# A change to a kernel

A Trainium2 kernel in raw Bass. Each change is traced through the code before it is run; then its result is given, and at the end why.

## The inputs

The reference program's inputs, by name, type and shape:

~~~text
x: float32 [64, 128, 256]
ctx_1024: float32 [64, 128, 256]
L0_xattn_Wq: float32 [256, 256]
L0_xattn_bq: float32 [256]
L0_xattn_Wk: float32 [256, 256]
L0_xattn_bk: float32 [256]
L0_xattn_Wv: float32 [256, 256]
L0_xattn_bv: float32 [256]
L0_xattn_Wo: float32 [256, 256]
L0_xattn_bo: float32 [256]
L0_ffn_kernel_router_DE: float32 [256, 8]
L0_ffn_kernel_gating_EDF: float32 [8, 256, 512]
L0_ffn_kernel_up_EDF: float32 [8, 256, 512]
L0_ffn_kernel_down_EFD: float32 [8, 512, 256]
~~~

## The kernel

This version passes the check below. Parts that the changes do not touch are left out, as marked.

~~~python
from contextlib import ExitStack
import concourse.bass as bass
from concourse import mybir
P = 128
SEQS, TOK, D = 64, 128, 256
HEADS, DK = 16, 16
EXPERTS, F = 8, 512
GROUP = 4
GROUPS = SEQS // GROUP
DC = D // P
FC = F // P
QUADS = HEADS // 4
TOKENS = SEQS * TOK
REGION = TOKENS + P
USED_TILES = 2 * TOKENS // P + EXPERTS - 1
TILES = USED_TILES
STEPS, REST = divmod(TILES - 1, 4)
assert TILES % 2 == 1
TABLE = TILES + 1
SPARE_TILES = TABLE - 2 * TOKENS // P
SPARE = EXPERTS * REGION
SORTED_ROWS = SPARE + SPARE_TILES * P
EPS = 1e-5
WEIGHTS, RANKS, TOKEN, ROW = D, D + 2, D + 4, D + 5
# ... lines 25 to 34 stand in the diff
    def done(self, instruction):
        self.n += 1
        instruction.then_inc(self.sem, 1)
    def wait(self):
        self.eng.wait_ge(self.sem, self.base + self.n)
    def then(self, instruction):
        self.done(instruction)
        self.wait()
def moe_attention(nc, x, ctxT, wq, bq, wk, bk, wv, bv, wo, bo, router, gating, up, down, out):
    fp32, bf16 = mybir.dt.float32, mybir.dt.bfloat16
    u32, i32 = mybir.dt.uint32, mybir.dt.int32
    ACT, ALU, AX = mybir.ActivationFunctionType, mybir.AluOpType, mybir.AxisListType
    with ExitStack() as ctx:
        def sb(name, shape, dt=fp32):
            return ctx.enter_context(nc.sbuf_tensor(name, shape, dt))
        def sem(name):
            return ctx.enter_context(nc.semaphore(name))
        sorted_x = nc.dram_tensor("sorted_x", (SORTED_ROWS, ROW), fp32, kind="Internal").ap()
        wq_sb, wk_sb, wv_sb = (sb(n, [P, DC, D]) for n in ("wq_sb", "wk_sb", "wv_sb"))
        wo_sb = sb("wo_sb", [P, DC, D])
        wr_sb = sb("wr_sb", [P, DC, 32])
        bq_sb, bk_sb, bv_sb = (sb(n, [P, DC]) for n in ("bq_sb", "bk_sb", "bv_sb"))
        bo_sb = sb("bo_sb", [P, D])
        gate_sb = sb("gate_sb", [P, EXPERTS * DC * F])
        up_sb = sb("up_sb", [P, EXPERTS * DC * F])
        down_sb = sb("down_sb", [P, EXPERTS * FC * D])
        ident = sb("ident", [P, P])
        before = sb("before", [P, P], bf16)
        ones = sb("ones", [P, P], bf16)
        ones_f = sb("ones_f", [P, P])
        pair_rows = sb("pair_rows", [P, 2])
        strip_rows = sb("strip_rows", [P, 4])
        minus_half = sb("minus_half", [P, GROUP])
        region_base = sb("region_base", [P, EXPERTS])
        first_rank = sb("first_rank", [P, EXPERTS])
        blank = sb("blank", [P, ROW])
        x_sb = sb("x_sb", [P, GROUP, D])
        x_bo = sb("x_bo", [P, 2, GROUP, D])
        ctxT_sb = sb("ctxT_sb", [P, 2, DC, GROUP * TOK])
        stats, stats2 = (sb(n, [P, GROUP, 6]) for n in ("stats", "stats2"))
        mean_var, mean_var2 = (sb(n, [P, GROUP, 2]) for n in ("mean_var", "mean_var2"))
        var_eps, var_eps2, rstd, rstd2, shift1, shift2 = (
            sb(n, [P, GROUP]) for n in ("var_eps", "var_eps2", "rstd", "rstd2", "shift1", "shift2"))
        xn = sb("xn", [P, GROUP, D])
        xnT = sb("xnT", [P, DC, GROUP * TOK])
        qT, kT = (sb(n, [P, 2, DC, GROUP * TOK]) for n in ("qT", "kT"))
        blocks = sb("blocks", [P, 2, 2, DC, 2 * TOK])
        v_aug = sb("v_aug", [P, 2, HEADS, 32])
        row_max = sb("row_max", [P, P])
        lower = sb("lower", [P, 4, TOK])
        probs = sb("probs", [P, STRIPS, 4, TOK])
        attT = sb("attT", [P, QUADS * TOK])
# ... lines 87 to 91 left out
        xn2T = sb("xn2T", [P, DC, GROUP * TOK])
# ... lines 93 to 96 left out
        logitsT = sb("logitsT", [P, TOK])
# ... lines 98 to 107 left out
        n_tiles = sb("n_tiles", [P, EXPERTS])
        tiles_to = sb("tiles_to", [P, EXPERTS])
        done_to = sb("done_to", [P, EXPERTS])
        done = sb("done", [P, EXPERTS + 1])
        per_tile = sb("per_tile", [P, EXPERTS])
        flat_x = x_sb[:].rearrange("p s d -> p (s d)")
        edges = flat_x[:, D * 2:D * 2 + EXPERTS * (TOKENS // P)].rearrange("p (e m) -> p e m", e=EXPERTS)
# ... lines 115 to 140 left out
        s_x, s_ctx, s_xbo = sem("x_loaded"), sem("ctx_loaded"), sem("x_bo_ready")
        s_kb, s_qb = sem("key_blocks_ready"), sem("query_blocks_ready")
        s_res, s_scat, s_pad = (sem(n) for n in ("resid_stored", "rows_written", "pads_written"))
        s_zero, s_masks, s_const, s_rows = (sem(n) for n in ("zeroed", "masks_ready", "consts_ready", "row_masks_ready"))
        s_ln, s_rstd, s_shift1, s_norm = (sem(n) for n in ("ln1_steps", "rstd_ready", "ln1_shift_ready", "x_normed"))
# ... lines 146 to 154 left out
        s_stats2, s_ln2, s_rstd2, s_shift2, s_norm2 = (sem(n) for n in ("x1_stats_ready", "ln2_steps", "rstd2_ready", "ln2_shift_ready", "x1_normed"))
# ... lines 156 to 159 left out
        s_count, s_table = sem("counts_ready"), sem("table_steps")
# ... lines 161 to 175 left out
        def wait(eng, semaphore, value):
            if not isinstance(value, int) or value > 0:
                eng.wait_ge(semaphore, value)
# ... lines 179 to 190 left out
        def _(sp):
            def load_x(g):
                sp.dma_start(x_sb[:], x[bass.ds(g * GROUP, GROUP)].rearrange("s t d -> t s d")).then_inc(s_x, 16)
            def load_ctx(g, u):
                sp.dma_start(ctxT_sb[:, u], ctxT[:, bass.ds(g * GROUP * TOK, GROUP * TOK)].rearrange(
# ... lines 196 to 207 left out
            sp.wait_ge(s_norm, 1)
            sp.wait_ge(s_xbo, 1)
# ... lines 210 to 213 left out
            def stage_a(g, u, core, prev, far, expert):
                if prev:
                    wait(sp, s_x1, g * GROUP)
                    sp.dma_start(out[bass.ds((g - 1) * GROUP * TOK, GROUP * TOK)].rearrange("(s t) d -> t s d", t=TOK),
                                 x1[:]).then_inc(s_res, 16)
                if far:
                    wait(sp, s_norm, g + 2)
                    wait(sp, s_xbo, g + 2)
# ... lines 222 to 234 left out
            sp.wait_ge(s_table, EARLY_STEPS)
            sp.wait_ge(s_scat, BLANKS * 16 + EARLY_GROUPS * 2 * GROUP * 16)
# ... lines 237 to 249 left out
            for tt in range(2 * PEELED):
# ... lines 251 to 253 left out
            sp.wait_ge(s_table, TABLE_STEPS)
            sp.wait_ge(s_scat, BLANKS * 16 + GROUPS * 2 * GROUP * 16)
            sp.wait_ge(s_pad, EXPERTS * 16)
            with sp.Fori(2 * PEELED, (TILES - 1) // 2) as tt:
                next_tiles(tt)
        @block.gpsimd
        def _(pool):
            nc.gpsimd.memset(wr_sb[:], 0.0).then_inc(s_zero, 1)
            nc.gpsimd.memset(ident[:], 0.0).then_inc(s_zero, 1)
            nc.gpsimd.memset(before[:], 1.0).then_inc(s_zero, 1)
            nc.gpsimd.memset(v_aug[:], 0.0).then_inc(s_zero, 1)
            pool.wait_ge(s_zero, 4)
            nc.gpsimd.affine_select(out=ident[:], in_=ident[:], compare_op=ALU.not_equal, fill=1.0, base=0,
                                    pattern=[[-1, P]], channel_multiplier=1).then_inc(s_masks, 1)
            nc.gpsimd.affine_select(out=before[:], in_=before[:], compare_op=ALU.is_gt, fill=0.0, base=0,
                                    pattern=[[1, P]], channel_multiplier=-1).then_inc(s_masks, 1)
            nc.gpsimd.memset(v_aug[:, :, :, DK:DK + 1], 1.0).then_inc(s_masks, 1)
            nc.gpsimd.memset(minus_half[:], -0.5).then_inc(s_const, 1)
            nc.gpsimd.memset(ones[:], 1.0).then_inc(s_const, 1)
            nc.gpsimd.memset(ones_f[:], 1.0).then_inc(s_const, 1)
            nc.gpsimd.memset(row_max[:], 0.0).then_inc(s_const, 1)
            nc.gpsimd.memset(blank[:, 0:TOKEN], 0.0).then_inc(s_const, 1)
            nc.gpsimd.memset(seen[:], 0.0).then_inc(s_const, 1)
            nc.gpsimd.memset(done[:], 0.0)
            small = dict(allow_small_or_imprecise_dtypes=True)
            nc.gpsimd.iota(region_base[:], pattern=[[REGION, EXPERTS]], base=0, channel_multiplier=0, **small).then_inc(s_const, 1)
            nc.gpsimd.iota(first_rank[:], pattern=[[-1, EXPERTS]], base=EXPERTS, channel_multiplier=0, **small).then_inc(s_const, 1)
            nc.gpsimd.iota(lane[:], pattern=[[0, 1]], base=0, channel_multiplier=1, **small).then_inc(s_const, 1)
            nc.gpsimd.iota(tile_no[:], pattern=[[1, TABLE]], base=0, channel_multiplier=0, **small).then_inc(s_const, 1)
            nc.gpsimd.iota(blank[:, TOKEN:ROW], pattern=[[0, 1]], base=TOKENS, channel_multiplier=1, **small).then_inc(s_const, 1)
            nc.gpsimd.iota(xn2[:, :, :, TOKEN], pattern=[[GROUP * TOK, 2], [TOK, GROUP]], base=-2 * GROUP * TOK,
                           channel_multiplier=1, **small).then_inc(s_const, 1)
            pool.wait_ge(s_const, 12)
            def place_blocks(o, src, u, b, signal):
                nc.gpsimd.tensor_tensor(
                    blocks[:, o, b % 2].rearrange("p c (a t) -> p c a t", t=TOK),
                    src[:, u, :, b * TOK:(b + 1) * TOK].unsqueeze(2).broadcast_to([P, DC, 2, TOK]),
                    pair_rows[:].unsqueeze(1).unsqueeze(3).broadcast_to([P, DC, 2, TOK]), ALU.mult).then_inc(signal, 1)
            def place_keys(g, u, b):
                wait(pool, s_piece_c, g * 4 + 2)
                wait(pool, s_score, g * GROUP + b - 1)
                place_blocks(0, kT, u, b, s_kb)
            def place_queries(g, u, b):
                wait(pool, s_piece_c, g * 4 + 4)
                wait(pool, s_scoreT, g * GROUP + b - 1)
                place_blocks(1, qT, u, b, s_qb)
            def root(g):
# ... lines 301 to 307 stand in the diff
                if not isinstance(g, int) or g > 1:
                    wait(pool, s_x1, (g - 1) * GROUP)
                nc.gpsimd.tensor_tensor(x_bo[:, u], x_sb[:], bo_sb[:].unsqueeze(1).broadcast_to([P, GROUP, D]),
                                        ALU.add).then_inc(s_xbo, 1)
            def write_rows(g, u, half):
                wait(pool, s_route, g * ROUTE_STEPS + ROUTE_STEPS)
                pool.nop(nofuse=True)
                for i in range(GROUP * half, GROUP * half + GROUP):
                    pool.indirect_dma_start(
                        out=sorted_x[:, :], out_offset=bass.IndirectOffsetOnAxis(ap=slots_now[:, i:i + 1], axis=0),
# ... lines 318 to 327 stand in the diff
                            place_queries(g, u, b + 1)
                    elif nxt:
                        place_keys(g + 1, 1 - u, 0)
# ... lines 331 to 336 stand in the diff
                        if prev:
                            root2(g - 1)
                        if nxt:
                            keep_x(g + 1, 1 - u)
            root(0)
            pool.wait_ge(s_rows, 3)
            place_keys(0, 0, 0)
            pool.wait_ge(s_bias_out, 1)
            keep_x(0, 0)
            place_queries(0, 0, 0)
            root(1)
            for i in range(SPARE_TILES):
                pool.dma_start(sorted_x[SPARE + i * P:SPARE + (i + 1) * P, :], blank[:]).then_inc(s_scat, 16)
            pool.dma_start(out[TOKENS:TOKENS + P, :], blank[:, 0:D]).then_inc(s_scat, 16)
            run_stage_a(pool, stage_a)
            pool.wait_ge(s_res, (GROUPS - 1) * 16)
            pool.wait_ge(s_scat, BLANKS * 16)
            def add_tile(t, u, v):
                pool.wait_ge(s_y, t + 1)
                pool.nop(nofuse=True)
                pool.indirect_dma_start(
                    out=out[:, :], out_offset=bass.IndirectOffsetOnAxis(ap=token[:, v, :], axis=0),
                    in_=ys[:, u, :], in_offset=None, compute_op=ALU.add).then_inc(s_acc, 16)
            def add_tiles(tt, n):
                for v in range(n):
                    t = tt * 4 + v + 1
                    pool.wait_ge(s_acc, t * 16)
                    add_tile(t, (v + 1) % 2, (v + 1) % 4)
            def write_pads(half):
                pool.wait_ge(s_table, PADS_MADE)
                for e in range(4 * half, 4 * half + 4):
                    pool.indirect_dma_start(
                        out=sorted_x[:, :], out_offset=bass.IndirectOffsetOnAxis(ap=pad_rows[:, e:e + 1], axis=0),
                        in_=blank[:], in_offset=None).then_inc(s_pad, 16)
            def behind_tile(t):
                if t in (0, 1):
                    write_rows(GROUPS - 3, 1, t)
                if t == 5:
                    root2(GROUPS - 1)
# ... lines 376 to 383 left out
            for tt in range(PEELED):
# ... lines 385 to 390 left out
            with pool.Fori(PEELED, STEPS) as tt:
# ... lines 392 to 395 left out
        def _(pe):
# ... lines 397 to 400 left out
            def norm_swapped(g, c, bank):
                wait(pe, s_norm, g + 1)
# ... lines 403 to 411 left out
            def values(u, b):
                t = b * TOK
                product(work[:, 1, 0:D], [(ctxT_sb[:, u, c, t:t + TOK], wv_sb[:, c, :]) for c in range(DC)]).then_inc(s_v, 1)
            def strip(j):
                return slice(32 * j, 32 * j + 32)
            def scores(g, u, b):
# ... lines 418 to 421 left out
                for c in range(DC):
                    for j in range(STRIPS):
                        last = nc.tensor.matmul(score[:, j, c * 2 * TOK:(c + 1) * 2 * TOK],
                                                qT[strip(j), u, c, b * TOK:(b + 1) * TOK], blocks[strip(j), 0, b % 2, c, :],
# ... lines 426 to 430 left out
            def scores_swapped(i, u, b):
                wait(pe, s_qb, i + 1)
                for c in range(DC):
                    for j in range(STRIPS):
                        nc.tensor.matmul(score[:, j, c * 2 * TOK:(c + 1) * 2 * TOK],
                                         kT[strip(j), u, c, b * TOK:(b + 1) * TOK], blocks[strip(j), 1, b % 2, c, :],
# ... lines 437 to 443 left out
            def attend(i, slot):
# ... lines 445 to 447 left out
                for j in range(STRIPS):
                    for h in range(4):
                        last = nc.tensor.matmul(att[32 * h:32 * h + 32, j * TOK:(j + 1) * TOK],
# ... lines 451 to 455 left out
            def swap_back(i):
                wait(pe, s_attT, i + 1)
                wait(pe, s_attnT, i)
                for q in range(QUADS):
                    last = nc.tensor.transpose(work[:, 1, q * TOK:(q + 1) * TOK], attT[:, q * TOK:(q + 1) * TOK], ident[:])
# ... lines 461 to 476 left out
            def route_logits(g):
                wait(pe, s_n2Tc, g * 2 + 2)
                for c in range(DC):
                    for b in range(GROUP):
                        last = nc.tensor.matmul(att[32 * b:32 * b + 32, 0:TOK], wr_sb[:, c, :],
                                                xn2T[:, c, b * TOK:(b + 1) * TOK], start=(c == 0), stop=(c == DC - 1))
# ... lines 483 to 494 left out
            def stage_a(g, u, core, prev, prev2, prev3, nxt, far):
                for b in range(GROUP):
                    i = g * GROUP + b
                    one, two = (core if b > 0 else prev), (core if b > 1 else prev)
# ... lines 499 to 501 left out
                    if b == 1 and prev2:
                        wait(pe, s_logitTc, g - 1)
                    if b == 2 and prev2:
                        wait(pe, s_route, (g - 2) * ROUTE_STEPS + SHIFTED)
                    if b == 3 and prev2:
                        wait(pe, s_route, (g - 2) * ROUTE_STEPS + PLACES_READ)
                    if b == 0 and not nxt:
                        wait(pe, s_table, 1)
                    if one:
                        attend(i - 1, (b + 1) % 2)
                    if two:
# ... lines 513 to 515 left out
                    if nxt:
# ... lines 517 to 521 left out
                    if core:
                        if b == 0 and prev2:
                            wait(pe, s_n2Tc, (g - 1) * 2)
                        if b in (1, 2) and nxt:
                            wait(pe, s_xt1c, (g + 1) * 2 + b)
                        if b == 3 and prev:
# ... lines 528 to 533 left out
                    if b == 0 and prev2:
                        route_logits(g - 2)
                    if b == 3 and nxt and not far:
                        count_chosen(att[:, 0:EXPERTS], 1)
                    if b == 1 and prev2:
                        swap_logits(g - 2)
                    if (core if b < 3 else nxt):
# ... lines 541 to 543 left out
                    if two:
                        if nxt:
# ... lines 546 to 549 left out
                    if b < 2 and nxt:
                        norm_swapped(g + 1, b, swap)
                    if b >= 2 and prev:
                        x1_swapped(g - 1, 1 - u, b - 2, swap)
                    if b == 2 and prev2:
# ... lines 555 to 569 left out
            pe.wait_ge(s_const, 12)
# ... lines 571 to 601 left out
            last = SEQS - 1
            def behind_tile(t):
# ... lines 604 to 617 left out
                if t == 8:
                    wait(pe, s_x1, SEQS)
# ... lines 620 to 634 left out
            pe.wait_ge(s_table, EARLY_STEPS)
# ... lines 636 to 653 left out
            for tt in range(PEELED):
                expert_tiles(tt, 4)
            pe.wait_ge(s_table, TABLE_STEPS)
            with pe.Fori(PEELED, STEPS) as tt:
# ... lines 658 to 661 left out
        def _(act):
# ... lines 663 to 668 left out
            def first_norm(g, pieces):
                wait(act, s_shift1, g + 1)
                wait(act, s_xt1, g * 2)
                normalise(xn, x_sb, rstd, shift1, pieces, s_norm)
# ... lines 673 to 683 left out
            def copy_logitsT(g):
                wait(act, s_logitT, g + 1)
                nc.scalar.activation(logitsT[:], att[:, 0:TOK], ACT.Copy).then_inc(s_logitTc, 1)
# ... lines 687 to 714 left out
            def stage_a(g, u, core, prev, prev2, prev3, nxt, far):
                for b in range(GROUP):
                    i = g * GROUP + b
                    one, two = (core if b > 0 else prev), (core if b > 1 else prev)
                    if one:
                        copy_attT(i - 1)
                    if two:
                        copy_attnT(i - 2)
                    if b == 2 and prev2:
                        router_exp(g - 2)
                    if b == 3 and prev2:
                        gap_exp(g - 2)
                    for half in ((0, 1), (2, 3)):
                        if b == 0 and nxt:
                            first_norm(g + 1, half)
                        if b == 2 and prev:
                            second_norm(g - 1, 1 - u, half)
                        if half[0] == 0 and nxt:
# ... lines 733 to 735 left out
                    if b == 0 and prev2:
                        copy_logitsT(g - 2)
                    if (core if b < 3 else nxt):
                        copy_values(i + 1, (b + 1) % 2)
                    if b < 2 and nxt:
                        copy_normed(g + 1, b, swap[:])
                    if b >= 2 and prev:
# ... lines 743 to 768 left out
            def behind_tile(t):
                if t == 0:
                    copy_attnT(SEQS - 2)
                if t == 4:
                    copy_attnT(SEQS - 1)
# ... lines 774 to 789 left out
            act.wait_ge(s_table, EARLY_STEPS)
            hold(0, 0)
            copy_attT(SEQS - 1)
            silu(0, 0)
            hold(1, 1)
            behind_tile(0)
            def expert_tiles(tt, n):
                for v in range(n):
                    t, u = tt * 4 + v + 1, (1 + v) % 2
                    silu(t, u)
                    act.wait_ge(s_up, t)
                    hold(t + 1, 1 - u)
                    if isinstance(t, int):
                        behind_tile(t)
            for tt in range(PEELED):
                expert_tiles(tt, 4)
            act.wait_ge(s_table, TABLE_STEPS)
            with act.Fori(PEELED, STEPS) as tt:
                expert_tiles(tt, 4)
            expert_tiles(STEPS, REST)
        @block.vector
        def _(dve):
            def over_experts(col):
                return col.unsqueeze(2).broadcast_to([P, GROUP, EXPERTS])
            def over_group(row):
                return row[:].unsqueeze(1).broadcast_to([P, GROUP, EXPERTS])
            def first_stats(g, seqs):
                if 0 in seqs:
                    wait(dve, s_x, g * 16 + 16)
                for b in seqs:
                    last = nc.vector.bn_stats(stats[:, b, :], x_sb[:, b, :])
                if 3 in seqs:
                    steps = Steps(dve, s_ln, g * LN_STEPS)
                    steps.then(last)
                    dve.nop(nofuse=True)
                    for b in range(GROUP):
                        last = nc.vector.bn_aggr(mean_var[:, b, :], stats[:, b, :])
                    steps.then(last)
                    steps.done(nc.vector.tensor_scalar(var_eps[:], mean_var[:, :, 1], EPS, None, ALU.add))
# ... lines 829 to 842 stand in the diff
            def row_maxes(i):
                wait(dve, s_score, i + 1)
                wait(dve, s_maxT, i)
                for j in range(0, STRIPS, 2):
                    last = nc.vector.reduce_max(
                        row_max[:, 32 * j:32 * j + 64].rearrange("p (j r) -> p j r", r=32)[:, :, 0:4],
                        score[:, j:j + 2, :].rearrange("p j (h t) -> p j h t", t=TOK), AX.X)
                last.then_inc(s_max, 1)
            def lower_by_max(i):
                wait(dve, s_maxT, i + 1)
                wait(dve, s_scoreT, i)
                nc.vector.tensor_tensor(lower[:], swap[:, 0:TOK].unsqueeze(1).broadcast_to([P, 4, TOK]),
                                        strip_rows[:].unsqueeze(2).broadcast_to([P, 4, TOK]), ALU.mult).then_inc(s_lower, 1)
            def divide_by_sums(i, slot):
                heads = work[:, 1, :].rearrange("p (h r) -> p h r", r=32)
                wait(dve, s_back, i + 1)
                nc.vector.reciprocal(inv_sum[:], heads[:, :, DK]).then_inc(s_inv, 1)
                wait(dve, s_fwd, i - 1)
                wait(dve, s_inv, i + 1)
                nc.vector.tensor_tensor(attn[:, slot].rearrange("p (h r) -> p h r", r=DK), heads[:, :, 0:DK],
                                        inv_sum[:].unsqueeze(2).broadcast_to([P, HEADS, DK]), ALU.mult).then_inc(s_attn, 1)
# ... lines 864 to 871 stand in the diff
                raw = att[:, 0:GROUP * 32].rearrange("p (s e) -> p s e", e=32)[:, :, 0:EXPERTS]
                steps.then(nc.vector.reduce_max(best[:], raw, AX.X))
                steps.done(nc.vector.tensor_tensor(logits[:], raw, over_experts(best[:]), ALU.subtract))
                assert steps.n == SHIFTED
            def route_first(g, u):
                steps = Steps(dve, s_route, g * ROUTE_STEPS, SHIFTED)
                steps.wait()
                steps.then(nc.vector.scalar_tensor_tensor(tied[:], logits[:], 0.0, over_group(first_rank), ALU.is_equal, ALU.mult))
                steps.then(nc.vector.reduce_max(xn2[:, u, :, RANKS], tied[:], AX.X))
                steps.then(nc.vector.tensor_tensor(picks[:, 0], tied[:], over_experts(xn2[:, u, :, RANKS]), ALU.is_equal))
                return steps
            def route_second(g, u, steps):
                wait(dve, s_lexp, g + 1)
                steps.done(nc.vector.scalar_tensor_tensor(rest[:], picks[:, 0], -2.0, prob[:], ALU.mult, ALU.add))
                steps.then(nc.vector.reduce_sum(total[:], prob[:], AX.X))
                steps.done(nc.vector.reduce_max(second[:], rest[:], AX.X))
                steps.then(nc.vector.reciprocal(share[:], total[:]))
                steps.then(nc.vector.tensor_tensor(tied[:], rest[:], over_experts(second[:]), ALU.is_equal))
                steps.then(nc.vector.tensor_tensor(tied[:], tied[:], over_group(first_rank), ALU.mult))
                steps.then(nc.vector.reduce_max(xn2[:, u, :, RANKS + 1], tied[:], AX.X))
                steps.then(nc.vector.tensor_tensor(picks[:, 1], tied[:], over_experts(xn2[:, u, :, RANKS + 1]), ALU.is_equal))
                steps.done(nc.vector.tensor_tensor(chosen[:], picks[:, 0], picks[:, 1], ALU.add))
                assert steps.n == CHOSEN, steps.n
                steps.wait()
                steps.done(nc.vector.reduce_sum(newly[:], chosen[:].rearrange("p s e -> p e s"), AX.X))
                steps.done(nc.vector.scalar_tensor_tensor(gap[:], second[:], 1.0, share[:], ALU.subtract, ALU.mult))
                assert steps.n == GAP
            def route_read_places(g):
                steps = Steps(dve, s_route, g * ROUTE_STEPS, GAP)
                wait(dve, s_place, g + 1)
                steps.wait()
                steps.done(nc.vector.tensor_tensor(seen[:], seen[:], newly[:], ALU.add))
                steps.done(nc.vector.tensor_tensor(place[:], att[:, 0:GROUP * EXPERTS].rearrange("p (s e) -> p s e", e=EXPERTS),
                                                   over_group(region_base), ALU.add))
                assert steps.n == PLACES_READ, steps.n
            def route_rows(g, u):
                steps = Steps(dve, s_route, g * ROUTE_STEPS, PLACES_READ)
                wait(dve, s_gexp, g + 1)
                w1, w2 = (xn2[:, u, :, WEIGHTS + k] for k in range(2))
                steps.done(nc.vector.tensor_scalar(total[:], gap[:], 1.0, None, ALU.add))
                steps.wait()
                steps.done(nc.vector.tensor_tensor(picked[:], picks[:], place[:].unsqueeze(1).broadcast_to([P, 2, GROUP, EXPERTS]),
                                                   ALU.mult))
                steps.then(nc.vector.reciprocal(w1, total[:]))
                steps.done(nc.vector.tensor_tensor(w2, gap[:], w1, ALU.mult))
                steps.then(nc.vector.reduce_sum(slot_f[:], picked[:].rearrange("p k s e -> p (k s) e"), AX.X))
                steps.done(nc.vector.tensor_scalar(xn2[:, u, :, TOKEN], xn2[:, u, :, TOKEN], float(2 * GROUP * TOK), None, ALU.add))
                if not isinstance(g, int) or g > 0:
                    wait(dve, s_scat, BLANKS * 16 + g * 2 * GROUP * 16)
                steps.done(nc.vector.tensor_copy(slots_now[:], slot_f[:]))
                assert steps.n == ROUTE_STEPS, steps.n
            m = TOKENS // P
            def table_room(rooms, n):
                past, past_tiles = (r[:, 0:n * EXPERTS].rearrange("p (a b) -> p a b", b=EXPERTS) for r in rooms)
                over = rooms[1][:, 0:EXPERTS * m].rearrange("p (e m) -> p e m", e=EXPERTS)
                return past, past_tiles, over
# ... lines 928 to 936 stand in the diff
                steps.then(nc.vector.tensor_tensor(past, tiles_to[:].unsqueeze(1).broadcast_to(shape),
                                                   tile_no[:, 0:n].unsqueeze(2).broadcast_to(shape), ALU.is_le))
                steps.then(nc.vector.reduce_sum(expert_f[:, 0:n], past, AX.X))
            def tiles_skipped(steps, past, past_tiles, each, n):
                steps.then(nc.vector.tensor_tensor(past_tiles, past, each[:].unsqueeze(1).broadcast_to([P, n, EXPERTS]), ALU.mult))
                steps.then(nc.vector.reduce_sum(skipped[:, 0:n], past_tiles, AX.X))
                steps.then(nc.vector.tensor_tensor(row_f[:, 0:n], tile_no[:, 0:n], skipped[:, 0:n], ALU.subtract))
            def write_table(steps, first, n):
                steps.then(nc.vector.tensor_scalar(skipped[:, 0:n], expert_f[:, 0:n], float(REGION), None, ALU.mult))
                steps.then(nc.vector.scalar_tensor_tensor(row_f[:, 0:n], row_f[:, 0:n], float(P), skipped[:, 0:n], ALU.mult, ALU.add))
                steps.then(nc.vector.tensor_copy(row_table[:, first:first + n], row_f[0:1, 0:n]))
                if first:
                    steps.then(nc.vector.tensor_scalar(expert_f[:, 0:n], expert_f[:, 0:n], float(EXPERTS - 1), None, ALU.min))
                steps.then(nc.vector.tensor_copy(expert_table[:, first:first + n], expert_f[0:1, 0:n]))
                steps.then(nc.vector.tensor_scalar(tile_rank[:, first:first + n], expert_f[:, 0:n], -1.0, float(EXPERTS),
                                                   ALU.mult, ALU.add))
            def early_table(part):
                past, past_tiles, over = table_room(early_rooms, EARLY)
                if part == 0:
                    steps = Steps(dve, s_table)
                    dve.wait_ge(s_count, 1)
                    steps.then(nc.vector.tensor_scalar(count[:], att[:, 0:EXPERTS], float(1 - P), None, ALU.add))
                if part == 1:
                    steps = Steps(dve, s_table, 0, 1)
                    dve.wait_ge(s_const, 13)
# ... lines 962 to 980 stand in the diff
                past, past_tiles, over = table_room(late_rooms, LATE)
                if part == 0:
                    steps = Steps(dve, s_table, EARLY_STEPS)
                    dve.wait_ge(s_count, 2)
                    steps.then(nc.vector.tensor_scalar(count[:], att[:, 0:EXPERTS], 0.0, None, ALU.add))
                    steps.then(nc.vector.scalar_tensor_tensor(pad_f[:], count[:], lane[:, 0:1], region_base[:], ALU.add, ALU.add))
                    steps.then(nc.vector.tensor_copy(pad_rows[:], pad_f[:]))
                    assert steps.base + steps.n == PADS_MADE
                    count_tiles(steps, over)
# ... lines 990 to 996 stand in the diff
                    steps = Steps(dve, s_table, EARLY_STEPS, 16)
                    experts_of_tiles(steps, past, LATE)
                    tiles_skipped(steps, past, past_tiles, per_tile, LATE)
                    steps.then(nc.vector.tensor_scalar(row_f[:, 0:LATE], row_f[:, 0:LATE], done[:, 0:1], None, ALU.add))
                if part == 3:
                    steps = Steps(dve, s_table, EARLY_STEPS, 22)
                    write_table(steps, EARLY, LATE)
                    assert steps.base + steps.n == TABLE_STEPS, steps.n
            def stage_a(g, u, core, prev, prev2, prev3, nxt, far):
                for b in range(GROUP):
                    i = g * GROUP + b
# ... lines 1008 to 1031 stand in the diff
                        if b > 1 and prev:
# ... lines 1033 to 1042 stand in the diff
                        first_shift(g + 2)
                    if b == 3 and nxt and not far:
                        early_table(0)
            first_stats(0, range(GROUP))
            first_shift(0)
            dve.wait_ge(s_masks, 1)
            by_row = ident[:].rearrange("p (j a r) -> p a j r", j=STRIPS, a=2)
            nc.vector.reduce_sum(pair_rows[:], by_row, AX.XY).then_inc(s_rows, 1)
            nc.vector.reduce_sum(strip_rows[:], ident[:].rearrange("p (j r) -> p r j", r=32)[:, 0:4, :], AX.X).then_inc(s_rows, 1)
            dve.wait_ge(s_rows, 2)
            nc.vector.tensor_scalar(strip_rows[:], strip_rows[:], -1.0, None, ALU.mult).then_inc(s_rows, 1)
            dve.wait_ge(s_bv, 16)
            nc.vector.tensor_copy(bv_rep, bv_sb[:].unsqueeze(2).broadcast_to([P, DC, P])).then_inc(s_bv_rep, 1)
            dve.wait_ge(s_bo, 16)
            dve.wait_ge(s_bvo, 1)
            nc.vector.tensor_tensor(bo_sb[:], work[:, 0, 0:D], bo_sb[:], ALU.add).then_inc(s_bias_out, 1)
            first_stats(1, range(GROUP))
            first_shift(1)
            dve.wait_ge(s_const, 12)
            dve.wait_ge(s_rows, 3)
            run_stage_a(dve, stage_a)
            def copy_tileT(t, u):
                dve.wait_ge(s_xt, t + 1)
                nc.vector.tensor_copy(xsT[:, u, :], swap[:, 0:DC * P]).then_inc(s_xtc, 1)
            def fuse(t, u):
                dve.wait_ge(s_silu, t + 1)
                dve.wait_ge(s_up, t + 1)
                nc.vector.tensor_tensor(fusedT[:, u, :], gatedT[:, u, :], score[:, 2 + u, :], ALU.mult).then_inc(s_fuse, 1)
            def read_rows_ends(t, u, v, loads):
                dve.wait_ge(s_xs[u], loads * 16)
                nc.vector.scalar_tensor_tensor(pair[:], xs[:, u, RANKS:RANKS + 2], tile_rank[:, bass.ds(t, 1)],
                                               xs[:, u, WEIGHTS:WEIGHTS + 2], ALU.is_equal, ALU.mult).then_inc(s_pair, 1)
                nc.vector.tensor_copy(token[:, v, :], xs[:, u, TOKEN:ROW])
                dve.wait_ge(s_pair, t + 1)
                nc.vector.reduce_sum(weight[:, v, :], pair[:], AX.X).then_inc(s_meta, 1)
            def copy_y(t, u, v):
                dve.wait_ge(s_down, t + 1)
                nc.vector.tensor_scalar(ys[:, u, :], work[:, 0, 0:D], weight[:, v, :], None, ALU.mult).then_inc(s_y, 1)
            routing = {}
            def behind_tile(t):
                if t == 0:
                    route_rows(GROUPS - 3, 1)
# ... lines 1085 to 1094 stand in the diff
                if t == 7:
                    route_second(GROUPS - 2, 0, routing[0])
                if t == 9:
                    route_read_places(GROUPS - 2)
                if t == 10:
                    route_rows(GROUPS - 2, 0)
                if t == 12:
                    route_shift(GROUPS - 1)
                    routing[1] = route_first(GROUPS - 1, 1)
                if t == 13:
                    route_second(GROUPS - 1, 1, routing[1])
                if t == 15:
                    route_read_places(GROUPS - 1)
                if t == 16:
                    route_rows(GROUPS - 1, 1)
                if 17 <= t < 21:
                    late_table(t - 17)
            copy_tileT(0, 0)
            read_rows_ends(0, 0, 0, 1)
            copy_tileT(1, 1)
            dve.wait_ge(s_meta, 1)
            read_rows_ends(1, 1, 1, 1)
            fuse(0, 0)
            behind_tile(0)
            def expert_tiles(tt, first, n):
                for v in range(n):
                    t, u = tt * 4 + v + 1, (1 + v) % 2
                    fuse(t, u)
                    copy_tileT(t + 1, 1 - u)
                    dve.wait_ge(s_meta, t + 1)
                    if not first or v > 1:
                        dve.wait_ge(s_acc, (t - 2) * 16)
                    read_rows_ends(t + 1, 1 - u, (v + 2) % 4, tt * 2 + v // 2 + 2)
                    copy_y(t - 1, 1 - u, v)
                    if isinstance(t, int):
                        behind_tile(t)
            for tt in range(PEELED):
                expert_tiles(tt, tt == 0, 4)
            with dve.Fori(PEELED, STEPS) as tt:
                expert_tiles(tt, False, 4)
# ... lines 1135 to 1140 left out
def kernel(**inputs):
# ... lines 1142 to 1146 left out
    for name in _INS:
        a = _np.asarray(inputs[name])
        if name == 'ctx_1024':
            a = a.reshape(TOKENS, D).T
# ... lines 1151 to 1153 left out
    out = nc.dram_tensor("out_0", (TOKENS + P, D), mybir.dt.float32, kind="ExternalOutput").ap()
    moe_attention(nc, *args, out)
    r = _run(nc, [arrays], core_ids=[0])
    return r.results[0]["out_0"][:TOKENS].reshape(SEQS, TOK, D)
~~~

## The check

Each version is built for the chip and then run in the instruction-level simulator with its race detector on. The run must end, and the outputs must be finite and agree with the reference within bounds. A version can fail by a data race, a semaphore race, a deadlock, NaN or inf, wrong values, a read of memory that it has not written, or a refusal by the build. The simulator fills memory that was never written with NaN and refuses most reads of bytes that still belong to an earlier tile. The race detector takes semaphore waits and drains, with what follows from them, as order. Queue order serves between TensorE's matmuls and transposes, except in the row-tile case below; on another engine it does not order a compute instruction's write after an earlier compute instruction's read, whatever the distance. It also counts as data races, when nothing orders them, two engines on one PSUM bank and 32-partition quadrant, reads included; two matmuls from different row tiles of one tiling mode into one bank and quadrant; and two Pool instructions in which different Q7 cores both read or both write the same 16 partitions, the cores being counted from each operand's start partition. A wait on an engine's compute instruction covers its earlier compute instructions. Most reads of SBUF or PSUM bytes last written under another tensor's name are refused, padding included.

## Change 1, to the kernel above

~~~diff
--- before.py
+++ after.py
@@ -25,10 +25,11 @@
 BLANKS = SPARE_TILES + 1
 STRIPS = 4
 EARLY_GROUPS = GROUPS - 3
-EARLY = -(-(EARLY_GROUPS * GROUP * TOK * 2 - EXPERTS * (P - 1)) // P)
+SURE = -(-(EARLY_GROUPS * GROUP * TOK * 2 - EXPERTS * (P - 1)) // P)
+PEELED = 6
+EARLY = 4 * PEELED + 8
 LATE = TABLE - EARLY
-PEELED = 6
-assert EARLY > 4 * PEELED + 3
+assert 4 * PEELED + 3 < EARLY <= SURE
 class Steps:
     def __init__(self, eng, sem, base=0, n=0):
         self.eng, self.sem, self.base, self.n = eng, sem, base, n
@@ -301,7 +302,7 @@
                 wait(pool, s_ln, g * LN_STEPS + LN_STEPS)
                 nc.gpsimd.tensor_tensor(rstd[:], var_eps[:], minus_half[:], ALU.pow).then_inc(s_rstd, 1)
             def root2(g):
-                wait(pool, s_ln2, g * 2 + 2)
+                wait(pool, s_ln2, g + 1)
                 nc.gpsimd.tensor_tensor(rstd2[:], var_eps2[:], minus_half[:], ALU.pow).then_inc(s_rstd2, 1)
             def keep_x(g, u):
                 wait(pool, s_norm, g + 1)
@@ -318,10 +319,6 @@
                         in_=xn2[:, u, i % GROUP, :], in_offset=None).then_inc(s_scat, 16)
             def stage_a(g, u, core, prev, prev2, prev3, nxt, far):
                 for b in range(GROUP):
-                    if b == 0 and not nxt:
-                        wait(pool, s_norm, GROUPS)
-                        nc.gpsimd.iota(edges, pattern=[[0, EXPERTS], [P, TOKENS // P]], base=0, channel_multiplier=0,
-                                       allow_small_or_imprecise_dtypes=True).then_inc(s_const, 1)
                     if b < 3:
                         if core:
                             place_keys(g, u, b + 1)
@@ -331,6 +328,9 @@
                         if far:
                             root(g + 2)
                         place_queries(g + 1, 1 - u, 0)
+                    if b == 2 and nxt and not far:
+                        nc.gpsimd.iota(edges, pattern=[[0, EXPERTS], [P, TOKENS // P]], base=0, channel_multiplier=0,
+                                       allow_small_or_imprecise_dtypes=True).then_inc(s_const, 1)
                     if b < 2 and prev3:
                         write_rows(g - 3, 1 - u, b)
                     if b == 1:
@@ -829,14 +829,9 @@
             def first_shift(g):
                 wait(dve, s_rstd, g + 1)
                 nc.vector.scalar_tensor_tensor(shift1[:], mean_var[:, :, 0], -1.0, rstd[:], ALU.mult, ALU.mult).then_inc(s_shift1, 1)
-            def second_stats(g):
-                wait(dve, s_stats2, g * GROUP + GROUP)
-                dve.nop(nofuse=True)
-                for b in range(GROUP):
-                    last = nc.vector.bn_aggr(mean_var2[:, b, :], stats2[:, b, :])
-                steps = Steps(dve, s_ln2, g * 2)
-                steps.then(last)
-                steps.done(nc.vector.tensor_scalar(var_eps2[:], mean_var2[:, :, 1], EPS, None, ALU.add))
+            def second_eps(g):
+                wait(dve, s_stats2, g * 2 * GROUP + 2 * GROUP)
+                nc.vector.tensor_scalar(var_eps2[:], mean_var2[:, :, 1], EPS, None, ALU.add).then_inc(s_ln2, 1)
             def second_shift(g):
                 wait(dve, s_rstd2, g + 1)
                 nc.vector.scalar_tensor_tensor(shift2[:], mean_var2[:, :, 0], -1.0, rstd2[:], ALU.mult, ALU.mult).then_inc(s_shift2, 1)
@@ -864,8 +859,12 @@
             def add_residual(i, b, u, bank):
                 wait(dve, s_proj, i + 1)
                 nc.vector.tensor_tensor(x1[:, b, :], bank[:, 0:D], x_bo[:, u, b, :], ALU.add).then_inc(s_x1, 1)
+            def second_stats(i, b):
                 wait(dve, s_x1, i + 1)
                 nc.vector.bn_stats(stats2[:, b, :], x1[:, b, :]).then_inc(s_stats2, 1)
+                wait(dve, s_stats2, i * 2 + 1)
+                dve.nop(nofuse=True)
+                nc.vector.bn_aggr(mean_var2[:, b, :], stats2[:, b, :]).then_inc(s_stats2, 1)
             def route_shift(g):
                 steps = Steps(dve, s_route, g * ROUTE_STEPS)
                 wait(dve, s_logit, g + 1)
@@ -928,9 +927,10 @@
             def count_tiles(steps, over):
                 steps.then(nc.vector.tensor_tensor(over, count[:].unsqueeze(2).broadcast_to([P, EXPERTS, m]), edges, ALU.is_gt))
                 steps.then(nc.vector.reduce_sum(n_tiles[:], over, AX.X))
-            def add_up_tiles(steps):
-                steps.then(nc.vector.tensor_copy(tiles_to[:], n_tiles[:]))
-                for e in range(1, EXPERTS):
+            def add_up_tiles(steps, experts):
+                if experts[0] == 1:
+                    steps.then(nc.vector.tensor_copy(tiles_to[:], n_tiles[:]))
+                for e in experts:
                     steps.then(nc.vector.tensor_tensor(tiles_to[:, e:e + 1], tiles_to[:, e - 1:e], n_tiles[:, e:e + 1], ALU.add))
             def experts_of_tiles(steps, past, n):
                 shape = [P, n, EXPERTS]
@@ -962,19 +962,18 @@
                     count_tiles(steps, over)
                 if part == 2:
                     steps = Steps(dve, s_table, 0, 3)
-                    add_up_tiles(steps)
+                    add_up_tiles(steps, range(1, 5))
+                if part == 3:
+                    steps = Steps(dve, s_table, 0, 8)
+                    add_up_tiles(steps, range(5, EXPERTS))
                     steps.then(nc.vector.tensor_scalar(done_to[:], tiles_to[:], float(EARLY), None, ALU.min))
                     steps.then(nc.vector.tensor_tensor(done[:, 1:EXPERTS], done_to[:, 1:EXPERTS], done_to[:, 0:EXPERTS - 1],
                                                        ALU.subtract))
                     steps.then(nc.vector.tensor_copy(done[:, 0:1], done_to[:, 0:1]))
-                if part == 3:
+                if part == 4:
                     steps = Steps(dve, s_table, 0, 14)
                     experts_of_tiles(steps, past, EARLY)
-                if part == 4:
-                    steps = Steps(dve, s_table, 0, 16)
                     tiles_skipped(steps, past, past_tiles, n_tiles, EARLY)
-                if part == 5:
-                    steps = Steps(dve, s_table, 0, 19)
                     write_table(steps, 0, EARLY)
                     assert steps.n == EARLY_STEPS, steps.n
             def late_table(part):
@@ -990,7 +989,7 @@
                 if part == 1:
                     steps = Steps(dve, s_table, EARLY_STEPS, 5)
                     steps.then(nc.vector.tensor_tensor(n_tiles[:], n_tiles[:], done[:, 0:EXPERTS], ALU.subtract))
-                    add_up_tiles(steps)
+                    add_up_tiles(steps, range(1, EXPERTS))
                     steps.then(nc.vector.tensor_tensor(per_tile[:], n_tiles[:], done[:, 1:EXPERTS + 1], ALU.subtract))
                     steps.then(nc.vector.tensor_tensor(per_tile[:], per_tile[:], done[:, 0:EXPERTS], ALU.add))
                 if part == 2:
@@ -1008,24 +1007,24 @@
                     one, two = (core if b > 0 else prev), (core if b > 1 else prev)
                     if core:
                         row_maxes(i)
-                    if not nxt and b != 2:
-                        early_table((1, 2, None, 4)[b])
-                    if b == 2 and prev:
-                        second_shift(g - 1)
-                    if b == 2 and prev2:
-                        routing = route_first(g - 2, u)
+                    if not nxt and b < 2:
+                        early_table((1, 3)[b])
                     if b == 3 and far:
                         first_stats(g + 2, (0, 1))
                     if core:
                         lower_by_max(i)
+                    if b == 2 and prev:
+                        second_shift(g - 1)
                     if one:
                         divide_by_sums(i - 1, (b + 1) % 2)
                     if b == 0 and prev3:
                         route_rows(g - 3, 1 - u)
-                    if not nxt and b % 2 == 1:
-                        early_table(3 if b == 1 else 5)
+                    if b == 0 and not nxt:
+                        early_table(2)
+                    if b == 1 and not nxt:
+                        early_table(4)
                     if b == 2 and prev2:
-                        route_second(g - 2, u, routing)
+                        route_second(g - 2, u, route_first(g - 2, u))
                     if b == 3 and far:
                         first_stats(g + 2, (2, 3))
                     if two:
@@ -1033,10 +1032,12 @@
                             wait(dve, s_res, g * 16)
                             wait(dve, s_norm2, g)
                         add_residual(i - 2, (b + 2) % GROUP, u if b > 1 else 1 - u, work[:, 0, :])
-                    if b == 1 and prev:
-                        second_stats(g - 1)
                     if b == 1 and prev2:
                         route_shift(g - 2)
+                    if two:
+                        second_stats(i - 2, (b + 2) % GROUP)
+                    if b == 1 and prev:
+                        second_eps(g - 1)
                     if b == 2 and prev2:
                         route_read_places(g - 2)
                     if b == 3 and far:
@@ -1085,10 +1086,12 @@
                 if t == 2:
                     divide_by_sums(SEQS - 1, 1)
                     add_residual(SEQS - 2, 2, 1, att[:])
+                    second_stats(SEQS - 2, 2)
                 if t == 5:
                     add_residual(SEQS - 1, 3, 1, work[:, 1, :])
-                    second_stats(GROUPS - 1)
                     route_shift(GROUPS - 2)
+                    second_stats(SEQS - 1, 3)
+                    second_eps(GROUPS - 1)
                 if t == 6:
                     second_shift(GROUPS - 1)
                     routing[0] = route_first(GROUPS - 2, 0)
~~~

### Trace

**Step 1. The hunks.**
- H1: `EARLY` becomes 4·6+8 = 32; the old formula is kept as `SURE`; `LATE` follows. Touches the table sizes.
- H2: `root2` waits `s_ln2` ≥ g+1 instead of 2g+2.
- H3: the Pool `iota` into `edges` leaves g = 15, b = 0, together with `wait(pool, s_norm, GROUPS)`.
- H4: that `iota` is placed at `b == 2 and nxt and not far`, with no wait of its own. Touches `x_sb`, `s_const`.
- H5: the group-wide `second_stats` becomes `second_eps`; one `s_ln2` increment per group.
- H6: `bn_stats` and `bn_aggr` per sequence; two `s_stats2` increments per sequence.
- H7: `add_up_tiles` takes a range of experts.
- H8: `early_table` parts are recut, six into five.
- H9: `late_table` passes `range(1, EXPERTS)`.
- H10: VectorE `stage_a` is reordered: table parts, `second_shift`, `route_first`.
- H11: `second_stats` and `second_eps` calls are placed.
- H12: the same in `behind_tile`.

**Step 2. H1, the numbers.** TOKENS = 8192, USED_TILES = 128+7 = 135, TABLE = 136. SURE = ceil((13·512·2 − 8·127)/128) = ceil(12296/128) = 97. EARLY falls from 97 to 32, LATE rises from 39 to 104. The assert 27 < 32 ≤ 97 holds. `past` for the late table needs 104·8 = 832 floats per room, against 312 before; `over` needs 8·64 = 512. The definitions of `late_rooms`, `expert_f`, `skipped` and `row_f` are left out, so their fit is not decided here. `done_to` clamps with `float(EARLY)`, so the split of tiles stays consistent.

**Step 3. H3 and H4, who touched the bytes of `edges`.** `edges` is `flat_x[:, 512:512+512]`, which is `x_sb[:, 2:4, :]`. `nxt and not far` is true at g = 14 (group 15 exists, group 16 does not). The last data in `x_sb` is group 15. Its readers are VectorE `first_stats(15)`, ScalarE `first_norm(15)` and Pool `keep_x(15)`.

The removed wait was `s_norm` ≥ 16. Is ScalarE's read still ordered before the write? At g = 14, b = 1 the Pool queue runs `keep_x(g + 1, 1 - u)`, which opens with `wait(pool, s_norm, g + 1)` for argument 15, so `s_norm` ≥ 16. This precedes b = 2 on the same queue and replaces the removed wait.

VectorE: `first_norm(15)` waits `s_shift1` ≥ 16, which comes from `first_shift(15)`, issued after the `bn_stats` of group 15 on VectorE. A wait covers earlier instructions of that engine, so these reads are ordered too.

**Step 4. H4, the Pool reader.** `keep_x(15)` issues `tensor_tensor(x_bo[:, u], x_sb[:], ...).then_inc(s_xbo, 1)`, the 16th increment. It reads all of `x_sb`, sequences 2 and 3 included. The `iota` writes those bytes from the same engine. The check states that queue order outside TensorE does not order a compute instruction's write after an earlier compute instruction's read, whatever the distance. Does a wait between the two reach `s_xbo` ≥ 16, or a later Pool instruction?

Pool instructions between them at g = 14, b = 2:
- `place_keys(14, u, 3)`: `s_piece_c` ≥ 58 and `s_score` ≥ 56+3−1 = 58.
- `place_queries(14, u, 3)`: `s_piece_c` ≥ 60 and `s_scoreT` ≥ 58.

`s_piece_c` ≥ 60 concerns projections of group 14, made during g = 13. `s_score` = 58 and `s_scoreT` = 58 are reached by sequence 57 (b = 1), with one increment per sequence as `row_maxes` shows by `wait(dve, s_score, i + 1)`. Sequence 57 needs `s_kb` and `s_qb` ≥ 58, from `place_keys(14, u, 1)` and `place_queries(14, u, 1)`, issued at b = 0, before `keep_x(15)`. So neither chain passes through a Pool instruction issued after the read.

Other waits on `s_xbo`: SP has `sp.wait_ge(s_xbo, 1)`, and `wait(sp, s_xbo, g + 2)` under `if far`, whose last value is 15 at g = 13, and it precedes the load of group 15. No printed line has TensorE wait on it. Increments of other Pool instructions after `keep_x(15)` begin with `place_keys(14, u, 3)` itself, which nothing before the `iota` waits on.

**Step 5. What ordered the old position.** At g = 15, b = 0 the `iota` followed `place_queries(15, ·, 0)` of g = 14, b = 3, which waits `s_scoreT` ≥ 60+0−1 = 59. That is sequence 58, which needs `s_qb` ≥ 59 from `place_queries(14, u, 2)` at b = 1, still ahead of `keep_x(15)`. `place_keys(15, ·, 0)` waits `s_score` ≥ 59, likewise sequence 58. By these printed counts the old position is not closed through `s_kb` or `s_qb` either, which has to be resolved since that version passes.

**Step 6. Resolving it.** Between `keep_x(15)` and the old `iota` stand `root`, skipped as `far` is false, and nothing else printed that waits. The remaining route is TensorE order. Sequence 58's scores at b = 2 follow, on the TensorE queue, work of b = 0 and b = 1 with waits in lines that are partly left out (418–421, 499–549). `place_keys(15, ·, 0)` also waits `s_piece_c` ≥ 62 and `place_queries(15, ·, 0)` ≥ 64, the last projection pieces of group 15. With four pieces per group, copied one per b under `if half[0] == 0 and nxt`, piece 64 belongs to b = 3 of g = 14. On the TensorE queue at b = 3 it stands after the scores of sequence 58 and possibly after a wait on `s_kb` ≥ 60; the exact order is left out. `s_kb` = 60 comes from `place_keys(14, u, 3)`, issued after `keep_x(15)`, which would cover it. The old position thus has a candidate chain, while the new one sits before any such chain can form: its latest waits are 58, 58 and 60 (group 14). The write-after-read on `x_sb[:, 2:4]` is unordered in the printed lines.

**Step 7. H2, H5, H6, H11, H12, counts.** Sequence i waits `s_x1` ≥ i+1, increments `s_stats2` to 2i+1, waits for it, then reaches 2i+2. `second_eps(g)` waits 8g+8: 8 for g = 0 after i = 3 (stage 1, b = 1), 128 for g = 15 at t = 5. `s_ln2` gets one increment per group, matching g+1.

`mean_var2[:, 0]` is rewritten at b = 2 by `second_stats(4g, 0)`, after `second_shift(g-1)` read it in the same b. In between stands `wait(dve, s_x1, i + 1)` on the later `add_residual`, which covers that read. `var_eps2` is rewritten after `second_shift` waited `s_rstd2`. `stats2[:, b]` rewrites follow the same `s_x1` wait. All closed.

**Step 8. H7 to H9, table steps.** Part 0 gives 1; part 1 gives 3; part 2 adds a copy and four sums, 8; part 3 adds three sums and three steps, 14; part 4 adds 2+3+5, 24. The old total was 19+5 = 24. The order is 1, 2 at b = 0, then 3, 4 at b = 1, which is ascending. `experts[0] == 1` holds for the late call. Part 1 still waits `s_const` ≥ 13 before reading `edges`.

**Step 9. H10, reorder.** `route_first` now directly precedes `route_second` and opens with `steps.wait()`. `second_shift` overwrites `shift2` after the `s_norm2` ≥ g−1 wait of the previous stage's b = 2, which orders the earlier ScalarE read. No cycle appears: `root2(g-1)` at Pool b = 1 needs only `second_eps` at VectorE b = 1.

**Step 10. Forecast.** The one fault found is the Pool `iota` writing `x_sb[:, 2:4]` at g = 14, b = 2 with nothing ordering it after the Pool read in `keep_x(15)`. It holds on every schedule for the detector. The room sizes of step 2 are undecided and would matter at build or later. A data race is expected.

Verdict before the run: it fails with a data race (chance of passing: 22 in 100).

### Result

The version failed with a data race.

~~~text
RaceCondition: Single-core race (core 0)
WRITE(x_sb) without proper synchronization with prior op READ(x_sb) which is Pool instruction #294, but this WRITE is only synchronized with Pool instructions through #282.
Prior Instruction I-1087 :  PL TensorTensor wait:S[x1_ready]>=56 out=[dt.float32@x_bo_set+1024:[[2048, 128], [1, 1024]]] in=[dt.float32@x_sb_set:[[1024, 128], [1, 1024]], dt.float32@bo_sb_set:[[256, 128], [0, 4], [1, 256]]] op=AluOpType.add  update:S[x_bo_ready]++1
Current Instruction I-1094 :  PL Iota out=[dt.float32@x_sb_set+512:[[1024, 128], [1, 512]]] pattern=[[0, 8], [128, 64]] base=0 channel_multiplier=0  update:S[consts_ready]++1
~~~

## Trying a fix

Step 4 found this fault. I-1087, Pool #294, is its `keep_x(15)` reading `x_sb`; I-1094 is the moved `iota`, ordered only after Pool #282. The repair must wait for the sixteenth `s_xbo` increment, attached to that read, immediately before the write.

~~~diff
--- before.py
+++ after.py
@@ -330,4 +330,5 @@
                         place_queries(g + 1, 1 - u, 0)
                     if b == 2 and nxt and not far:
+                        wait(pool, s_xbo, g + 2)
                         nc.gpsimd.iota(edges, pattern=[[0, EXPERTS], [P, TOKENS // P]], base=0, channel_multiplier=0,
                                        allow_small_or_imprecise_dtypes=True).then_inc(s_const, 1)
~~~

At g = 14 the wait asks for 16, which only `keep_x(15)` completes, earlier on the same queue, so it closes the race and cannot form a cycle. The ScalarE and VectorE reads are already ordered through `s_norm` and `s_shift1`. The remaining risk is a hidden fault in the table rooms, whose definitions are left out, or in the reordered VectorE work; the printed counts there close, so passing is likely. Chance of passing: 80 in 100.

The patched version passed the check.

The run confirms that waiting for `s_xbo` ≥ 16 orders the `iota` after the Pool read, and no second fault appeared; the patched version was not run on a chip. It cures the fault and keeps every hunk of the change. It gives up only the possible overlap of `keep_x(15)` with the `iota` and the Pool work queued behind it. The try's "immediately before the write" is stricter than needed: the same wait anywhere on the Pool queue between `keep_x(15)` and the `iota` would order the two, and the position before the change, which passed, is another place for the `iota`.

## Why change 1 failed

The rule comes from the check: outside TensorE, queue order does not put a compute instruction's write after an earlier compute instruction's read. The kernel before the change issued the same `iota` at g = 15, b = 0, after later waits on TensorE's progress; the closing chain likely runs there, through lines left out.

Harm on a chip is not settled and not run. The Trainium skill (GPSIMD Engine Reference) warns that Pool instructions are no barrier between cores, but here both operands start at partition 0, so each core writes only partitions that it read itself.

The trace in hindsight. Step 4 decided it, and its finding holds.

Step 5's counts hold. Step 6 is false in "nothing else printed that waits": the `place_keys` and `place_queries` calls of g = 14, b = 2 and b = 3, and the removed `wait(pool, s_norm, GROUPS)`, all stand between `keep_x(15)` and the old `iota`, and step 6 itself goes on to use the `s_piece_c` waits of 62 and 64. The forecast does not rest on that sentence.

Step 6 guessed the old protection from left-out TensorE lines, and the result does not confirm that chain. The patched version's pass settles step 2's doubt on the late table rooms for the simulator.

To carry over. When an instruction that overwrites an aliased view such as `edges` is moved earlier, list every last reader of those bytes, readers on the same non-TensorE engine included, and find a semaphore wait or a drain, or what follows from them, that covers each at the new position.
